# A change to a kernel

A Trainium2 kernel in raw Bass. Each change is traced through the code before it is run; then its result is given, and at the end why.

## The inputs

From the reference program:

~~~python
kernel_name = 'mk_xattn_ffn_d2_seqx_r4_04dcb5'
~~~

The reference program's inputs, by name, type and shape:

~~~text
x: float32 [1, 2048, 256]
ctx_768: float32 [1, 1601, 192]
L0_xattn_Wq: float32 [256, 512]
L0_xattn_Wk: float32 [192, 512]
L0_xattn_Wv: float32 [192, 512]
L0_xattn_Wo: float32 [512, 256]
L0_xattn_bo: float32 [256]
L0_ffn_W_exp: float32 [256, 1024]
L0_ffn_b_exp: float32 [1024]
L0_ffn_up_weights: float32 [10, 512, 2, 2]
L0_ffn_up_bias: float32 [1024]
L0_ffn_down_weights: float32 [10, 512, 2, 2]
L0_ffn_W_con: float32 [1024, 256]
L0_ffn_b_con: float32 [256]
L0_ffn_down_bias: float32 [256]
L1_xattn_Wq: float32 [256, 512]
L1_xattn_Wk: float32 [192, 512]
L1_xattn_Wv: float32 [192, 512]
L1_xattn_Wout: float32 [512, 256]
L1_xattn_bout: float32 [256]
L1_ffn_wqkv: float32 [2, 256, 1536]
L1_ffn_q_scale: float32 [2, 64]
L1_ffn_k_scale: float32 [2, 64]
L1_ffn_wo: float32 [2, 512, 256]
L1_ffn_ln_g: float32 [2, 256]
L1_ffn_ln_b: float32 [2, 256]
L1_ffn_w1: float32 [2, 256, 1364]
L1_ffn_b1: float32 [2, 1364]
L1_ffn_w2: float32 [2, 682, 256]
L1_ffn_b2: float32 [2, 256]
~~~

## The kernel

This version passes the check below. Parts that the changes do not touch are left out, as marked.

~~~python
import numpy as np
import concourse.bass as bass
from concourse import mybir
from contextlib import ExitStack
F32 = mybir.dt.float32
F32R = mybir.dt.float32r
BF16 = mybir.dt.bfloat16
ALU = mybir.AluOpType
ACT = mybir.ActivationFunctionType
AX = mybir.AxisListType
P = 128
NQ = 2048
D = 256
DT = D // P
NC_ = 1601
DC = 192
HEADS, DH = 8, 64
INNER = HEADS * DH
PAIRS = HEADS // 2
CH = 512
NCH = NQ // CH
KT = -(-NC_ // P)
LASTK = NC_ - (KT - 1) * P
EPS = 1e-5
HID0 = 4 * D
HT0 = HID0 // P
# ... lines 27 to 32 left out
NEG = -1e30
def key_rows(t):
    return P if t < KT - 1 else LASTK
# ... lines 36 to 47 left out
    def sb(self, name, shape, dt=F32):
        return self.stack.enter_context(self.nc.sbuf_tensor(f"{self.tag}_{name}", shape, dt))
    def ps(self, name, shape, dt=F32):
        return self.stack.enter_context(self.nc.psum_tensor(f"{self.tag}_{name}", shape, dt))
    def sem(self, name):
        self.sems.append(self.nc.alloc_semaphore(f"{self.tag}_{name}"))
        return self.sems[-1]
    def block(self):
        return self.stack.enter_context(self.nc.Block())
class Norm:
    def __init__(self, s, src, dst, ones_mean, eps, banks, source_ready=None):
        self.src, self.dst, self.ones_mean, self.eps, self.banks = src, dst, ones_mean, eps, banks
# ... lines 60 to 97 left out
    def square(self, act, c):
# ... lines 99 to 101 left out
        act.activation(self.sq[:, c % 2, :, :], self.dst[:, :, self.chunk(c)], ACT.Square).then_inc(self.squared, 1)
    def root(self, act, c):
# ... lines 104 to 106 left out
        act.activation(self.std[:, c % 2, :], self.var_ps[:, c % self.banks, :], ACT.Sqrt,
                       bias=self.eps[:, 0:1]).then_inc(self.std_done, 1)
# ... lines 109 to 113 left out
    def scale_all(self, pool):
        for c in range(NCH):
            pool.wait_ge(self.rstd_done, c + 1)
            pool.wait_ge(self.squared, c + 1)
            part = self.dst[:, :, self.chunk(c)]
            pool.tensor_tensor(part, part, self.rstd[:, c % 2:c % 2 + 1, :].broadcast_to([P, DT, CH]),
                               ALU.mult).then_inc(self.normed, 1)
def norm_phase(nc, tag, src, dst, ones_mean, eps):
    with Scope(nc, tag) as s:
        norm = Norm(s, src, dst, ones_mean, eps, 2)
        block = s.block()
        @block.tensor
        def _(pe):
            norm.mean(pe, 0)
            for c in range(1, NCH):
                norm.mean(pe, c)
                norm.variance(pe, c - 1)
            norm.variance(pe, NCH - 1)
        @block.scalar
        def _(act):
            for c in range(NCH):
                norm.square(act, c)
                norm.root(act, c)
        @block.vector
        def _(dve):
            norm.centre(dve, 0)
            for c in range(1, NCH):
                norm.centre(dve, c)
                norm.invert(dve, c - 1)
            norm.invert(dve, NCH - 1)
# ... lines 144 to 160 stand in the diff
        for g in range(TX // 4):
# ... lines 162 to 168 stand in the diff
            c, rest = divmod(n - lag, DT)
            return c if rest == 0 and 0 <= c < NCH else None
        block = s.block()
        @block.sync
# ... lines 173 to 178 stand in the diff
            pool.memset(ones_mean[:, :], 1.0 / D).then_inc(consts, 1)
            pool.memset(ones64[:, :], 1.0).then_inc(consts, 1)
            pool.memset(eps[:, :], EPS).then_inc(consts, 1)
            pool.wait_ge(ident_zero, 1)
            pool.affine_select(out=ident[:, :], in_=ident[:, :], compare_op=ALU.not_equal, fill=1.0,
                               base=0, pattern=[[-1, P]], channel_multiplier=1).then_inc(consts, 1)
            norm.scale_all(pool)
        @block.tensor
        def _(pe):
            pe.wait_ge(consts, 4)
            for n, (src, k, rows, tiles) in enumerate(groups):
# ... lines 190 to 196 stand in the diff
                    a = xin[:, t, k * P:k * P + rows] if src == "x" else cin[0:toks, t, k * P:k * P + rows]
                    last = pe.transpose(tp[0:rows, n % 4, j, 0:toks], a, ident[0:toks, 0:toks])
                last.then_inc(turned, 1)
                if due(n, 3) is not None:
                    norm.mean(pe, due(n, 3))
                if due(n, 5) is not None:
# ... lines 203 to 210 stand in the diff
        @block.vector
        def _(dve):
            for n, (src, k, rows, tiles) in enumerate(groups):
                dve.wait_ge(turned, n + 1)
                t0, toks = tiles[0][0] * P, sum(m for _, m in tiles)
                dst = resid if src == "x" else ctx_t
                dve.tensor_copy(dst[0:rows, k, t0:t0 + toks],
                                tp[0:rows, n % 4, :, :].rearrange("p j q -> p (j q)")[:, 0:toks]).then_inc(taken, 1)
                if due(n, 3) is not None:
                    norm.centre(dve, due(n, 3))
                if due(n, 6) is not None:
                    norm.invert(dve, due(n, 6))
KCOLS = [(0, CH), (CH, CH), (2 * CH, CH), (3 * CH, NC_ - 3 * CH)]
MCOLS = [(0, 400), (400, 400), (800, 400), (1199, 402)]
KEYW = NC_ + 1
# ... lines 226 to 231 stand in the diff
AHEAD = 3
MIDWAY = .5
KD_STEPS = (2, 2, 2, 1)
# ... lines 235 to 238 left out
def attention_order():
    units = lambda p, u: [("project", p, u, 0), ("split", p, u, 0)]
    query = lambda g: units(g // NCH, 4 + g % NCH) if g < CHUNKS else []
    maxima = lambda g: [("max", g, qt, j) for j in range(4) for qt in range(4)]
    def group(g):
        p, u = divmod(g - 1, NCH)
        keys = units(p + 1, u) if p + 1 < PAIRS else []
        m = maxima(g)
        out = m[:2] + keys[:1] + m[2:3] + keys[1:]
        if keys:
            out += [("half", p + 1, u, 0)] + m[3:4] + [("low", p + 1, u, 0)]
        else:
            out += m[3:4]
        q = query(g + 1)
        return out + m[4:12] + q[:1] + m[12:13] + q[1:] + m[13:] + [("gather", g, 0, 0)]
    def spread(few, many):
        out, left = [], list(few)
        for n, op in enumerate(many):
            while left and len(few) - len(left) <= n * len(few) / len(many):
# ... lines 258 to 271 stand in the diff
        stream += m[:1] + [("turn", g - 1, 0, 0)] * (g > 1) + m[1:]
        ends.append(len(stream))
    stream.append(("turn", CHUNKS - 1, 0, 0))
    ends.append(len(stream))
    sent = 0
    def fill(tiles):
        nonlocal sent
        g = int(tiles + AHEAD) // KT
        lo, hi = ([0] + ends + [ends[-1]])[min(g, len(ends)):][:2]
        while sent < lo + (hi - lo) * (tiles + AHEAD - g * KT) / KT and sent < len(stream):
# ... lines 282 to 286 left out
    for n in range(STEPS + 2):
        g, t = divmod(n, KT)
# ... lines 289 to 291 left out
        if t in VALUES_AFTER and (g or t > 1):
# ... lines 293 to 295 left out
            if valued % KT == 0:
                out.append(("evacuate", valued // KT - 1, 0, 0))
            fill(n + 1)
        if g and g < CHUNKS:
            if t == SUMS_AFTER:
                out.append(("sums", g - 1, 0, 0))
            if t in INVERT_AT:
                out.append(("invert", g - 1, INVERT_AT.index(t), 0))
            if t == DIVIDE_AT:
# ... lines 305 to 313 stand in the diff
        kd_hi = [s.sb(f"kd_hi{b}", [P, KEYW], F32R) for b in range(2)]
        kd_lo = [s.sb(f"kd_lo{b}", [P, KEYW], F32R) for b in range(2)]
        k_back = s.sb("k_back", [P, 2, CH])
        kd = s.sb("kd", [P, CH])
        v = s.sb("v", [P, KT, INNER])
        probs = s.sb("probs", [P, PBUFS, 2, CH])
        psum_p = s.sb("psum_p", [P, 2, 2, CH])
        av_sb = s.sb("av_sb", [P, 2, CH])
        s_sb = s.sb("s_sb", [P, 2, CH])
        o_sb = s.sb("o_sb", [P, 2, CH])
        shift = s.sb("shift", [P, 2, CH], F32R)
        ones_r = s.sb("ones_r", [P, P], F32R)
        mx = s.sb("mx", [P, 2, 8, 4])
        top = s.sb("top", [P, 2, 8])
        negmax_t = s.sb("negmax_t", [8, 2, P], F32R)
# ... lines 329 to 335 stand in the diff
        cast, k_copied, kd_made, kd_halved, kd_done = s.sem("cast"), s.sem("k_copied"), s.sem("kd_made"), s.sem("kd_halved"), s.sem("kd_done")
        topped, turned, shift_in = s.sem("topped"), s.sem("turned"), s.sem("shift_in")
        scored, exped, weighed, summed = s.sem("scored"), s.sem("exped"), s.sem("weighed"), s.sem("summed")
# ... lines 339 to 345 stand in the diff
        order = attention_order()
        units = {op[1:]: n for n, op in enumerate(op for op in order if op[0] == "project")}
        k_units = {op[1:]: n for n, op in enumerate(op for op in order if op[0] == "half")}
        slots, slot_reads, reads, kd_steps = {}, [], 0, 0
        reads_at, kd_at = {}, {}
        for op in order:
            if op[0] == "project":
                slots[op] = len(slot_reads)
                slot_reads.append(None)
            if op[0] == "split":
                here = slots[("project",) + op[1:]]
# ... lines 357 to 360 left out
                else:
                    reads += 1
                    slot_reads[here] = (ring_read, reads)
                    reads_at[("project",) + op[1:]] = reads
# ... lines 365 to 367 left out
            if op[0] in ("max", "turn"):
# ... lines 369 to 373 left out
        def adds_through(n):
            return n // KT * (KT - 1) + max(n % KT, 1)
        def k_block(u):
# ... lines 377 to 386 stand in the diff
                    sp.wait_ge(ring_read, reads_at[op])
                    for h in range(2):
                        sp.dma_start(shift[h * DH:h * DH + 1, g % 2, :].bitcast(F32).rearrange("a (t q) -> a t q", q=P),
                                     negmax_t[4 * h:4 * h + 4, g % 2, :].bitcast(F32)).then_inc(shift_in, 16)
                if kind == "divide":
                    p, c = divmod(g, NCH)
                    sp.wait_ge(outed, g + 1)
                    sp.dma_start(o_dram[p * P:(p + 1) * P, c * CH:(c + 1) * CH], o_sb[:, g % 2, :]).then_inc(o_stored[g % 2], 16)
            for i in range(2):
                sp.wait_ge(o_stored[i], 16 * CHUNKS // 2)
        @block.gpsimd
        def _(pool):
            pool.memset(shift[:, :, :].bitcast(F32), 0.0).then_inc(consts_set, 1)
            pool.memset(ones_r[:, :].bitcast(F32), 1.0).then_inc(consts_set, 1)
            for kind, n, _, _ in order:
                if kind == "scores":
                    g, t = divmod(n, KT)
                    if t == 0:
                        continue
                    rows = key_rows(t)
                    pool.wait_ge(exped, n + 1)
                    if t == 1:
                        if g >= 2:
                            pool.wait_ge(ring_full, slots[("sums", g - 2, 0, 0)] + 1)
                        a = probs[:, (n - 1) % PBUFS, :, :]
                    else:
                        pool.wait_ge(summed, adds_through(n) - 1)
# ... lines 414 to 423 stand in the diff
                    r = slots[op]
                    act.wait_ge(ring_full, r + 1)
                    if u < 4:
                        m = KCOLS[u][1]
                        if u < 3:
                            if (p, u) != (0, 0):
                                act.wait_ge(kd_made, kd_at[(p, u, 0)] - 2)
                            act.activation(k_back[:, u % 2, :], ring[:, r % RINGS, :], ACT.Copy).then_inc(k_copied, 1)
                        act.activation(k_hi[p % 2][:, k_block(u)], ring[:, r % RINGS, 0:m], ACT.Copy).then_inc(cast, 1)
                    else:
                        g = p * NCH + u - 4
                        act.activation(q_hi[g % QBUFS][:, :], ring[:, r % RINGS, :], ACT.Copy).then_inc(cast, 1)
                if kind == "half":
                    m = KCOLS[u][1]
# ... lines 438 to 446 stand in the diff
                    act.wait_ge(scored, n + 1)
                    if n >= PBUFS:
                        act.wait_ge(weighed, n - PBUFS + 1)
                        act.wait_ge(summed, adds_through(n - PBUFS))
                    act.activation(probs[0:rows, n % PBUFS, :, :], st[0:rows, n % 2, :, :], ACT.Exp,
                                   scale=DH ** -0.5).then_inc(exped, 1)
                if kind == "evacuate":
                    g = p
                    act.wait_ge(weighed, (g + 1) * KT)
                    if g >= 2:
                        act.wait_ge(outed, g - 1)
                    act.activation(av_sb[:, g % 2, :], av[:, :], ACT.Copy).then_inc(av_copied, 1)
                if kind == "sums":
                    g, r = p, slots[op]
                    act.wait_ge(ring_full, r + 1)
                    if g >= 2:
                        act.wait_ge(outed, g - 1)
                    act.activation(s_sb[:, g % 2, :], ring[:, r % RINGS, :], ACT.Copy).then_inc(sums_copied, 1)
        @block.vector
        def _(dve):
            for op in order:
                kind, p, u, t = op
                if kind == "split":
                    r = slots[("project", p, u, 0)]
                    bank = ring[:, r % RINGS, :]
                    dve.wait_ge(cast, units[(p, u, 0)] + 1)
                    if u < 4:
                        m = KCOLS[u][1]
                        first = min(m, BACK2)
                        if k_units[(p, u, 0)]:
                            dve.wait_ge(kd_done, k_units[(p, u, 0)])
                        if u == 0:
                            dve.tensor_copy(kd[:, 0:first], bank[:, 0:first]).then_inc(kd_made, 1)
# ... lines 480 to 483 left out
                        if m > first:
                            dve.wait_ge(k_copied, 3 * p + u + 1)
                            dve.tensor_tensor(kd[:, first:m], bank[:, first:m], k_back[:, u % 2, 0:m - first],
# ... lines 487 to 491 left out
                if kind == "low":
                    m = KCOLS[u][1]
# ... lines 494 to 496 left out
                if kind == "max":
# ... lines 498 to 500 left out
                    for h in range(2):
                        dve.wait_ge(ring_full, r + h + 1)
                        dve.reduce_max(mx[:, g % 2, 4 * h + u, t:t + 1], ring[:, (r + h) % RINGS, 0:MCOLS[t][1]],
                                       AX.X).then_inc(ring_read, 1)
                if kind == "gather":
                    g = p
                    dve.wait_ge(ring_read, reads_at[("max", g, 3, 3)])
                    if g >= 2:
                        dve.wait_ge(ring_full, slots[("turn", g - 2, 0, 0)] + 1)
                    dve.reduce_max(top[:, g % 2, :], mx[:, g % 2, :, :], AX.X).then_inc(topped, 1)
                if kind == "turn":
                    g, r = p, slots[op]
                    dve.wait_ge(ring_full, r + 1)
                    if g >= 2:
                        dve.wait_ge(shift_in, 32 * (g - 1))
                    dve.tensor_scalar(negmax_t[:, g % 2, :], ring[0:8, r % RINGS, 0:P], -1.0, None,
                                      ALU.mult).then_inc(ring_read, 1)
                if kind == "invert":
                    g, i = p, u
# ... lines 520 to 532 stand in the diff
            in_place = 0
            def ring_free(r):
                if r >= RINGS:
                    pe.wait_ge(*slot_reads[r - RINGS])
            for op in order:
# ... lines 538 to 567 stand in the diff
                    needed = max(units[(pair, n, 0)] + 1 for n in [4 + c] + list(range(min(t, 3) + 1)))
                    if needed > in_place:
                        in_place = needed
                        pe.wait_ge(cast, needed)
                    c0, m = MCOLS[t]
                    for h in range(2):
                        ring_free(r + h)
                        pe.matmul(ring[:, (r + h) % RINGS, 0:m], q_hi[g % QBUFS][halves[h], u * P:(u + 1) * P],
                                  k_hi[pair % 2][halves[h], c0:c0 + m], start=True, stop=True).then_inc(ring_full, 1)
                if kind == "turn":
                    ring_free(r)
                    pe.wait_ge(topped, p + 1)
                    pe.transpose(ring[0:8, r % RINGS, 0:P], top[:, p % 2, :], ident[:, :]).then_inc(ring_full, 1)
                if kind == "scores":
                    n = p
                    g, kt = divmod(n, KT)
                    pair = g // NCH
                    b = pair % 2
                    rows, keys = key_rows(kt), slice(kt * P, kt * P + key_rows(kt))
                    if n == 0:
                        pe.wait_ge(v_copied, KT)
                    if kt == 0:
                        pe.wait_ge(ring_read, reads_at[("project", pair, 4 + g % NCH, 0)])
# ... lines 591 to 595 left out
                    for i, (a, x) in enumerate(terms):
                        for h in range(2):
                            last = pe.matmul(st[0:rows, n % 2, h, :], a[halves[h], keys], x[halves[h], :],
# ... lines 599 to 606 left out
                if kind == "values":
                    n = p
                    g, kt = divmod(n, KT)
                    rows, pair = key_rows(kt), g // NCH
                    pe.wait_ge(exped, n + 1)
                    if kt == 0 and g:
                        pe.wait_ge(av_copied, g)
                    for h in range(2):
                        cols = slice((2 * pair + h) * DH, (2 * pair + h + 1) * DH)
# ... lines 616 to 618 left out
                if kind == "sums":
                    ring_free(r)
                    pe.wait_ge(summed, (p + 1) * (KT - 1))
# ... lines 622 to 624 left out
                    last.then_inc(ring_full, 1)
class Output:
    def __init__(self, s, o_dram, wo, bo, resid, banks):
        self.o_dram, self.wo, self.bo, self.resid, self.banks = o_dram, wo, bo, resid, banks
# ... lines 629 to 632 left out
        self.w_in = s.sem("o_w_in")
# ... lines 634 to 637 left out
    def load_chunk(self, sp, c):
        if c == 0:
            sp.dma_start(self.w[:, :, :], self.wo.rearrange("(k p) d -> p k d", p=P)).then_inc(self.w_in, 16)
        sp.dma_start(self.o[:, :, c * CH:(c + 1) * CH],
                     self.o_dram[:, c * CH:(c + 1) * CH].rearrange("(k p) q -> p k q", p=P)).then_inc(self.o_in[c], 16)
        if c == 0:
            sp.dma_start(self.bias[:, :], self.bo.rearrange("(k p) -> p k", p=P), allow_slow_non_contiguous=True).then_inc(self.bias_in, 16)
    def product(self, pe, i):
        n, k = divmod(i, PAIRS)
        c, m = divmod(n, DT)
        if i == 0:
            pe.wait_ge(self.w_in, 16)
# ... lines 650 to 653 left out
        last = pe.matmul(self.ps[:, n % self.banks, :], self.w[:, k, m * P:(m + 1) * P], self.o[:, k, c * CH:(c + 1) * CH],
                         start=k == 0, stop=k == PAIRS - 1)
        if k == PAIRS - 1:
            last.then_inc(self.made, 1)
    def add(self, dve, n):
# ... lines 659 to 662 left out
        part = self.resid[:, m, c * CH:(c + 1) * CH]
# ... lines 664 to 670 left out
        block = s.block()
        @block.sync
        def _(sp):
            for c in range(NCH):
                out.load_chunk(sp, c)
            constants.load(sp)
        @block.tensor
        def _(pe):
            per_chunk = DT * PAIRS
            for c in range(NCH + 1):
                for i in range(per_chunk):
                    if c < NCH:
                        out.product(pe, c * per_chunk + i)
                    if c and i == PAIRS:
                        norm.mean(pe, c - 1)
                if c:
                    norm.variance(pe, c - 1)
        @block.scalar
        def _(act):
            for c in range(NCH):
                norm.square(act, c)
                norm.root(act, c)
        @block.vector
        def _(dve):
            for c in range(NCH + 1):
                for m in range(DT):
                    if c < NCH:
                        out.add(dve, DT * c + m)
                    if m == 0 and c:
                        norm.centre(dve, c - 1)
                if c:
                    norm.invert(dve, c - 1)
            constants.convert_sel(dve)
        @block.gpsimd
        def _(pool):
            constants.convert_masks(pool)
            norm.scale_all(pool)
# ... lines 708 to 713 left out
def butterfly_phase(nc, a, ident, w_up, b_up, w_down, b_out, *attended):
    up_w, down_w = a["L0_ffn_up_weights"], a["L0_ffn_down_weights"]
    WD = D + 1
    ROWS = WITHIN * HT0
    with Scope(nc, "fold") as s:
# ... lines 719 to 722 left out
        rows = s.sb("rows", [ROWS, 2, P // 2, 4])
# ... lines 724 to 730 left out
        ring = s.ps("ring", [P, 4, CH])
# ... lines 732 to 734 left out
        ring_full, ring_read, kept, combined = s.sem("ring_full"), s.sem("ring_read"), s.sem("kept"), s.sem("combined")
# ... lines 736 to 739 left out
        block = s.block()
# ... lines 741 to 747 left out
        AHEAD = 16
# ... lines 749 to 771 left out
        def _(sp):
            slow = dict(allow_slow_non_contiguous=True)
            out.load_chunk(sp, 0)
            for d, w in enumerate((up_w, down_w)):
                sp.dma_start(rows[:, d, :, :], w[0:WITHIN].rearrange("s (t k) i j -> (s t) k (i j)", t=HT0)).then_inc(rows_in, 16)
            sp.dma_start(x[1][0][:, :, :], a["L0_ffn_W_con"].rearrange("(t p) d -> p t d", p=P)).then_inc(con_in, 16)
            for d, w in ((1, down_w), (0, up_w)):
                sp.dma_start(big[:, d, :, :], w[WITHIN:].rearrange("s (k p) i j -> (s k) p (i j)", p=P).rearrange("n p e -> p n e"),
                             **slow).then_inc(big_in, 16)
            sp.dma_start(exp[:, :, :], a["L0_ffn_W_exp"].rearrange("(k p) h -> p k h", p=P)).then_inc(exp_in, 16)
            sp.dma_start(pick[:, :, :], a["c_pick"]).then_inc(const_in, 16)
            out.load_chunk(sp, 1)
            sp.dma_start(perm[:, :, :], a["c_perm"]).then_inc(const_in, 16)
            sp.dma_start(x[0][1][:, :, D:WD], a["L0_ffn_b_exp"].rearrange("(t p a) -> p t a", p=P, a=1), **slow).then_inc(bias_in, 16)
            sp.dma_start(upb[:, :], a["L0_ffn_up_bias"].rearrange("(t p) -> p t", p=P), **slow).then_inc(bias_in, 16)
            for i, n in enumerate(("L0_ffn_b_con", "L0_ffn_down_bias")):
                sp.dma_start(biases[:, :, i], a[n].rearrange("(t p) -> p t", p=P), **slow).then_inc(bias_in, 16)
            for c in range(2, NCH):
                out.load_chunk(sp, c)
        @block.tensor
        def _(pe):
# ... lines 793 to 795 left out
            for n in range(IN):
# ... lines 797 to 799 left out
                last.then_inc(ring_full, 1)
# ... lines 801 to 812 left out
            done = AHEAD
            for n, item in enumerate(within):
# ... lines 815 to 825 left out
                src, _ = source(item)
                wd = WD if d == 0 else D
                pe.matmul(ring[:, r % 4, 0:wd], perm[:, st, :], src[:, t, :], start=True, stop=True).then_inc(ring_full, 1)
                for i in range(done, pieces_after(n)):
                    out.product(pe, i)
                done = pieces_after(n)
            for i in range(done, PIECES):
                out.product(pe, i)
            for n in range(IN):
                k, half = divmod(n, 2)
                pe.wait_ge(combined, len(items) if half else len(items) - 4)
# ... lines 837 to 841 left out
        def _(act):
            for m, item in enumerate(items):
                kind, d, st, t = item
                if m >= 4:
                    act.wait_ge(combined, m - 3)
                if m == 0:
                    act.wait_ge(con_in, 16)
                    act.wait_ge(big_in, 32)
                if kind == "within" and m == FIRST:
                    act.wait_ge(factor_done, 1)
                if done_before(item):
                    act.wait_ge(combined, done_before(item))
                elif d == 0:
                    act.wait_ge(ring_read, IN)
                    act.wait_ge(bias_in, 64)
                src, _ = source(item)
                wd = WD if d == 0 else D
                act.activation(tmp[:, m % 4, 0:wd], src[:, t, :], ACT.Copy, scale=factors(item)[0]).then_inc(kept, 1)
        @block.vector
        def _(dve):
            def combine(m, item):
                kind, d, st, t = item
                src, dst = source(item)
                wd = WD if d == 0 else D
                dve.wait_ge(kept, m + 1)
                if kind == "within":
                    n = m - FIRST
                    dve.wait_ge(ring_full, IN + n + 1)
# ... lines 870 to 878 left out
                dve.scalar_tensor_tensor(dst[:, t, :], partner, factors(item)[1], tmp[:, m % 4, 0:wd],
                                         ALU.mult, ALU.add).then_inc(combined, 1)
# ... lines 881 to 892 left out
            for m, item in enumerate(items):
                if m == 8:
                    for n in range(IN):
                        dve.wait_ge(ring_full, n + 1)
                        dve.tensor_copy(x[0][1][:, 2 * n:2 * n + 2, 0:D], ring[:, n, :].rearrange("p (t d) -> p t d", t=2)).then_inc(ring_read, 1)
                if m == 12:
                    dve.wait_ge(turned_done, 1)
                    for i in range(4):
                        dve.tensor_copy(sides[:, :, i, :], turned_w[:, i, :].rearrange("p (s t) -> p s t", t=HT0)).then_inc(sides_done, 1)
# ... lines 902 to 917 left out
            dve.tensor_tensor(b_up[:, :], x[0][0][:, :, D], upb[:, :], ALU.add)
            dve.tensor_tensor(b_out[:, :], biases[:, :, 0], biases[:, :, 1], ALU.add)
            for n in range(IN):
# ... lines 921 to 927 stand in the diff
        up_w = parts("up_w", [P, DT, HID0])
        down_w = parts("down_w", [P, HT0, D])
        x = parts("x", [P, 2, DT, CH])
        g = parts("g", [P, 2, HT0, CH])
# ... lines 932 to 934 left out
        made = s.sem("made")
        gelued = s.sem("gelued")
        out_done = s.sem("out_done")
# ... lines 938 to 946 stand in the diff
                pe.wait_ge(x_split, c + 1)
                for j in range(HT0):
                    if j == 2 and c >= 2:
                        norm.mean(pe, c - 2)
                    n = c * HT0 + j
                    if n >= 4:
                        pe.wait_ge(gelued, n - 3)
                    if c == 0 and j % 4 == 0:
                        pe.wait_ge(w_split, j // 4 + 1)
                    products = [(k, term) for k in range(DT) for term in TERMS]
                    for i, (k, (a, b)) in enumerate(products):
# ... lines 958 to 960 left out
            def down(c):
                for m in range(DT):
# ... lines 963 to 967 left out
                    if n == 0:
                        pe.wait_ge(w_split, 4)
                    products = [(j, term) for j in range(HT0) for term in TERMS]
                    for i, (j, (a, b)) in enumerate(products):
                        if m == 0 and i % len(TERMS) == 0:
                            pe.wait_ge(g_split, c * HT0 + j + 1)
# ... lines 974 to 985 left out
        def _(act):
            for n in range(NCH * HT0):
                c, j = divmod(n, HT0)
                act.wait_ge(made, n + 1)
                if n >= STAGED:
                    act.wait_ge(g_split, n - STAGED + 1)
                act.activation(gel[:, n % STAGED, :], hid[:, n % 4, :], ACT.Gelu, bias=b_up[:, j:j + 1]).then_inc(gelued, 1)
                if c >= 2 and j == HT0 // 2:
                    norm.square(act, c - 2)
                if c >= 2 and j == HT0 - 1:
                    norm.root(act, c - 2)
            for c in range(NCH - 2, NCH):
                norm.square(act, c)
                norm.root(act, c)
        @block.vector
        def _(dve):
            count = 0
            def split(dst, at, src, done):
                nonlocal count
                count += 1
                dve.tensor_copy(dst[0][at], src).then_inc(leading, 1)
                dve.wait_ge(leading, count)
                dve.tensor_tensor(dst[1][at], src, dst[0][at].bitcast(F32), ALU.subtract).then_inc(done, 1)
            def split_x(c):
                if c >= 2:
                    dve.wait_ge(made, (c - 1) * HT0)
                split(x, (slice(None), c % 2), hn[:, :, c * CH:(c + 1) * CH], x_split)
            def add(n):
                c, m = divmod(n, DT)
                dve.wait_ge(out_done, n + 1)
                part = resid[:, m, c * CH:(c + 1) * CH]
                dve.scalar_tensor_tensor(part, ps[:, m, :], b_out[:, m:m + 1], part, ALU.add, ALU.add).then_inc(added, 1)
            split_x(0)
            for i in range(2):
                half = (slice(None), slice(None), slice(i * CH, (i + 1) * CH))
                split(up_w, half, w_up[half], w_split)
            for c in range(NCH + 1):
                if c + 1 < NCH:
                    split_x(c + 1)
                for j in range(HT0):
# ... lines 1026 to 1031 left out
                    if c == 0 and j in (3, 6):
                        half = (slice(None), slice(j // 6 * HT0 // 2, (j // 6 + 1) * HT0 // 2))
# ... lines 1034 to 1044 left out
        def _(pool):
            norm.scale_all(pool)
# ... lines 1047 to 1049 left out
HALF = DH // 2
GROUP = 32
# ... lines 1052 to 1063 left out
def layer_phase(nc, tag, a, l, wqkv, y, y_mid, cst, ident, ones_mean, eps):
    with Scope(nc, tag) as s:
# ... lines 1066 to 1092 left out
        hn = s.sb("hn", [P, DT, CH])
# ... lines 1094 to 1098 left out
        ring = banks[:, 0:2, :]
# ... lines 1100 to 1102 left out
        sem = s.sem
        w_in, v_zero, table_in = sem("w_in"), sem("v_zero"), sem("table_in")
        ring_full, n2_full, st_full, tp_full, av_done = sem("ring_full"), sem("n2_full"), sem("st_full"), sem("tp_full"), sem("av_done")
        n2_part = sem("n2_part")
        raw_copied, squared, v_copied, norm_done = sem("raw_copied"), sem("squared"), sem("v_copied"), sem("norm_done")
        exped, pt_copied, o_copied = sem("exped"), sem("pt_copied"), sem("o_copied")
        clipped, rnormed, sin_done, qk_done = sem("clipped"), sem("rnormed"), sem("sin_done"), sem("qk_done")
        maxed, negged, inverted, p_normed, mid_done = sem("maxed"), sem("negged"), sem("inverted"), sem("p_normed"), sem("mid_done")
# ... lines 1111 to 1116 left out
        block = s.block()
        def st(u):
            at = 2 if u % 2 == 0 else 0
# ... lines 1120 to 1125 left out
        def ring_free(pe, c, pos):
            if pos < 2:
                if isinstance(c, int) and c == 0:
                    return
                pe.wait_ge(mid_done, DT * c + pos - 1)
            else:
                kind, n = RING_USES[pos - 2]
                sem, count = {"P": (squared, UNITS), "V": (v_copied, WPC), "B": (qk_done, UNITS)}[kind]
                pe.wait_ge(sem, count * c + n + 1)
# ... lines 1135 to 1147 left out
        def _(sp):
# ... lines 1149 to 1169 left out
            for c in range(NCH):
# ... lines 1171 to 1173 left out
                for j in range(UNITS):
# ... lines 1175 to 1177 left out
                    for r in range(0, P, HALF):
                        src = r + HALF if r % DH == 0 else r - HALF
# ... lines 1180 to 1185 left out
        def _(pe):
            def project(c, j):
# ... lines 1188 to 1214 left out
            def scores(c, u):
                w, m = divmod(u, PAIRS)
                first = isinstance(c, int) and c == 0
# ... lines 1218 to 1232 left out
            def turn(c, u):
# ... lines 1234 to 1330 left out
        def _(act):
# ... lines 1332 to 1338 left out
            def body(f, b):
# ... lines 1340 to 1364 left out
                for kind, n in MIDDLE:
# ... lines 1366 to 1371 left out
                    if kind == "E" and b is not None:
                        rows = hid_rows(n)
# ... lines 1374 to 1377 left out
                if f is not None:
                    first = isinstance(f, int) and f == 0
# ... lines 1380 to 1404 left out
        def _(dve):
# ... lines 1406 to 1410 left out
            def body(f, b):
# ... lines 1412 to 1433 left out
                    dve.scalar_tensor_tensor(inv_parts[:, :], inv_head[:, :].bitcast(F32), cst["low"][:, 0:1], norm,
                                             ALU.mult, ALU.add).then_inc(inv_split, 1)
# ... lines 1436 to 1462 left out
                if f is not None:
# ... lines 1464 to 1478 left out
                    for m in range(DT):
                        dve.wait_ge(ring_full, RING * f + RING_USES.index(("O", m)) + 1)
# ... lines 1481 to 1486 left out
            dve.wait_ge(w_in, 16 * NLOADS)
            iterations(dve, body)
        @block.gpsimd
        def _(pool):
            def body(f, b):
                if f is None:
                    return
                first = isinstance(f, int) and f == 0
# ... lines 1495 to 1499 left out
                for j in range(UNITS):
# ... lines 1501 to 1504 left out
                    pool.tensor_tensor(t_cos[:, j % 2, :], raw[:, j, :], table[:, 2 * i, :], ALU.mult).then_inc(cos_done, 1)
# ... lines 1506 to 1512 left out
def tables():
    t = np.arange(NQ, dtype=np.float32)
    half = np.arange(0, DH, 2, dtype=np.float32)
# ... lines 1516 to 1524 left out
    first = np.where((i < j) | (j < 0), NEG, 0.0).astype(np.float32)
# ... lines 1526 to 1530 left out
        for first in (0, GROUP // 2):
# ... lines 1532 to 1534 left out
    low = -(p % GROUP >= GROUP // 2).astype(np.float32).reshape(P, 1)
# ... lines 1536 to 1541 left out
class Constants:
# ... lines 1543 to 1547 left out
    def load(self, sp):
        sp.dma_start(self.sel_t[:, :, :], self.a["c_sel_t"]).then_inc(self.sel_in, 16)
        sp.dma_start(self.cst["low"][:, :], self.a["c_low"]).then_inc(self.loaded, 16)
# ... lines 1551 to 1554 left out
    def convert_masks(self, pool):
        pool.memset(self.y[:, :, 0:1], 0.0).then_inc(self.converted, 1)
        pool.memset(self.y_mid[:, :, 0:1], 0.0).then_inc(self.converted, 1)
        pool.tensor_copy(self.cst["ident_b"][:, :], self.cst["ident"][:, :]).then_inc(self.converted, 1)
# ... lines 1559 to 1577 left out
def store_phase(nc, a, b, ident, out):
    TX = NQ // P
    with Scope(nc, "store") as s:
# ... lines 1581 to 1587 left out
        block = s.block()
        @block.gpsimd
        def _(pool):
            for c in range(NCH):
                part = slice(c * CH, (c + 1) * CH)
                pool.tensor_tensor(y[:, :, part], a[:, :, part], b[:, :, part], ALU.add).then_inc(summed, 1)
        @block.tensor
        def _(pe):
            for n in range(TX // 2):
                pe.wait_ge(summed, n // 2 + 1)
                for j in range(2):
                    for k in range(DT):
                        t = 2 * n + j
                        last = pe.transpose(tp[:, n, j, k, :], y[:, k, t * P:(t + 1) * P], ident[:, :])
                last.then_inc(turned, 1)
        @block.vector
        def _(dve):
            for n in range(TX // 2):
                dve.wait_ge(turned, n + 1)
                dve.tensor_copy(o[:, 2 * n:2 * n + 2, :].rearrange("p j d -> p (j d)"),
                                tp[:, n, :, :, :].rearrange("p j k q -> p (j k q)")).then_inc(copied, 1)
        @block.sync
        def _(sp):
            ov = out.rearrange("b (t p) d -> p (b t) d", p=P)
            for n in range(4):
                sp.wait_ge(copied, 2 * (n + 1))
                sp.dma_start(ov[:, 4 * n:4 * n + 4, :], o[:, 4 * n:4 * n + 4, :]).then_inc(stored, 16)
            sp.wait_ge(stored, 64)
def transformer_kernel(nc, a, out):
    with Scope(nc, "all") as s:
        ident = s.sb("ident", [P, P])
        ones_mean = s.sb("ones_mean", [P, P])
        ones64 = s.sb("ones64", [P, DH])
        eps = s.sb("eps", [P, 1])
        resid = s.sb("resid", [P, DT, NQ])
        o_dram = nc.dram_tensor("o_scratch", (INNER, NQ), F32, kind="Internal").ap()
# ... lines 1624 to 1640 stand in the diff
        "L0_ffn_W_exp", "L0_ffn_b_exp", "L0_ffn_up_weights", "L0_ffn_up_bias", "L0_ffn_down_weights",
        "L0_ffn_W_con", "L0_ffn_b_con", "L0_ffn_down_bias",
        "L1_xattn_Wq", "L1_xattn_Wk", "L1_xattn_Wv", "L1_xattn_Wout", "L1_xattn_bout",
        "L1_ffn_wqkv", "L1_ffn_q_scale", "L1_ffn_k_scale", "L1_ffn_wo", "L1_ffn_ln_g", "L1_ffn_ln_b",
# ... lines 1645 to 1660 left out
~~~

## The check

Each version is built for the chip and then run in the instruction-level simulator with its race detector on. The run must end, and the outputs must be finite and agree with the reference within bounds. A version can fail by a data race, a semaphore race, a deadlock, NaN or inf, wrong values, a read of memory that it has not written, or a refusal by the build. The simulator fills memory that was never written with NaN and refuses most reads of bytes that still belong to an earlier tile.

## Change 1, to the kernel above

~~~diff
--- before.py
+++ after.py
@@ -144,17 +144,25 @@
         @block.gpsimd
         def _(pool):
             norm.scale_all(pool)
-def load_phase(nc, x, ctx, ident, ones_mean, ones64, eps, resid, ctx_t, hn):
+def load_attention_weights(eng, done, w, wv_sb, wq, wk, wv):
+    for dst, src in ((w[:, :, 0, :], wk), (wv_sb, wv)):
+        eng.dma_start(dst[:, 0, :], src[0:P, :]).then_inc(done, 16)
+        for h in range(2):
+            eng.dma_start(dst[h * DH:(h + 1) * DH, 1, :], src[P:DC, :]).then_inc(done, 16)
+    eng.dma_start(w[:, :, 1, :], wq.rearrange("(k p) n -> p k n", p=P)).then_inc(done, 16)
+    eng.wait_ge(done, 16 * 7)
+def load_phase(nc, x, ctx, ident, ones_mean, ones64, eps, resid, ctx_t, hn, *weights):
     xv = x.rearrange("b (t p) d -> p (b t) d", p=P)
     TX = NQ // P
     with Scope(nc, "load") as s:
         xin = s.sb("xin", [P, TX, D])
-        cin = s.sb("cin", [P, KT, DC])
+        cin = s.sb("cin", [P, KT, 2 * P])
         tp = s.ps("tp", [P, 4, 4, P])
         consts = s.sem("consts")
         ident_zero = s.sem("ident_zero")
         x_in = [s.sem(f"x_in{i}") for i in range(4)]
         c_in = s.sem("c_in")
+        w_in = s.sem("w_in")
         turned = s.sem("turned")
         taken = s.sem("taken")
         groups = []
@@ -162,7 +170,7 @@
             for k in range(DT):
                 groups.append(("x", k, P, [(4 * g + j, P) for j in range(4)]))
         for g in range(-(-KT // 4)):
-            for k, rows in ((0, P), (1, DC - P)):
+            for k, rows in ((0, P), (1, P)):
                 groups.append(("c", k, rows, [(t, key_rows(t)) for t in range(4 * g, min(4 * g + 4, KT))]))
         norm = Norm(s, resid, hn, ones_mean, eps, 2, (taken, lambda c: DT * (c + 1)))
         def due(n, lag):
@@ -173,6 +181,7 @@
         def _(sp):
             for i in range(4):
                 sp.dma_start(xin[:, 4 * i:4 * i + 4, :], xv[:, 4 * i:4 * i + 4, :]).then_inc(x_in[i], 16)
+            load_attention_weights(sp, w_in, *weights)
         @block.gpsimd
         def _(pool):
             pool.memset(ident[:, :], 0.0).then_inc(ident_zero, 1)
@@ -190,7 +199,7 @@
                 if src == "x":
                     pe.wait_ge(x_in[tiles[0][0] // 4], 16)
                 else:
-                    pe.wait_ge(c_in, 32)
+                    pe.wait_ge(c_in, 64)
                 if n >= 4:
                     pe.wait_ge(taken, n - 3)
                 for j, (t, toks) in enumerate(tiles):
@@ -203,8 +212,9 @@
                     norm.variance(pe, due(n, 5))
         @block.scalar
         def _(act):
-            act.dma_start(cin[:, 0:KT - 1, :], ctx[0, 0:(KT - 1) * P, :].rearrange("(t p) d -> p t d", p=P)).then_inc(c_in, 16)
-            act.dma_start(cin[0:LASTK, KT - 1, :], ctx[0, (KT - 1) * P:NC_, :]).then_inc(c_in, 16)
+            for at, dims in ((slice(0, DC), slice(0, DC)), (slice(DC, 2 * P), slice(P, DC))):
+                act.dma_start(cin[:, 0:KT - 1, at], ctx[0, 0:(KT - 1) * P, dims].rearrange("(t p) d -> p t d", p=P)).then_inc(c_in, 16)
+                act.dma_start(cin[0:LASTK, KT - 1, at], ctx[0, (KT - 1) * P:NC_, dims]).then_inc(c_in, 16)
             for c in range(NCH):
                 norm.square(act, c)
                 norm.root(act, c)
@@ -226,6 +236,7 @@
 BACK2 = 2 * P
 CHUNKS = PAIRS * NCH
 STEPS = CHUNKS * KT
+VPAIRS = -(-KT // 2)
 RINGS = 3
 QBUFS = 3
 PBUFS = 6
@@ -258,14 +269,16 @@
                 out.append(left.pop(0))
             out.append(op)
         return out + left
-    first = []
-    for op in [units(0, 4)] + [units(0, u) for u in range(4)]:
-        first += op
-        if op[0][2] < 4:
-            first += [("half", 0, op[0][2], 0), ("low", 0, op[0][2], 0)]
-    v_tiles = [("context", 0, t, 0) for t in range(KT)]
-    out = first + spread(v_tiles[:9] + query(1), maxima(0)) + [("gather", 0, 0, 0), v_tiles[9], ("turn", 0, 0, 0)]
-    out += v_tiles[10:]
+    first = units(0, 4)
+    for u in (0, 2):
+        first += [("project", 0, u, 0), ("project", 0, u + 1, 0)]
+        for i in (u, u + 1):
+            first += [("split", 0, i, 0), ("half", 0, i, 0), ("low", 0, i, 0)]
+    v_pairs = [("context", 0, n, 0) for n in range(VPAIRS)]
+    m, q = maxima(0), query(1)
+    out = first + spread(v_pairs[:5], m[:14]) + q[:1] + m[14:15] + q[1:] + m[15:]
+    out += [("gather", 0, 0, 0), v_pairs[5], ("turn", 0, 0, 0)]
+    out += v_pairs[6:]
     stream, ends = [], []
     for g in range(1, CHUNKS):
         m = group(g)
@@ -305,9 +318,8 @@
                 out.append(("divide", g - 1, 0, 0))
     g = CHUNKS - 1
     return out + [("sums", g, 0, 0)] + [("invert", g, i, 0) for i in range(4)] + [("divide", g, 0, 0)]
-def attention_phase(nc, tag, hn, ctx_t, wq, wk, wv, o_dram, ident, ones64):
+def attention_phase(nc, tag, hn, ctx_t, w, wv, o_dram, ident, ones64):
     with Scope(nc, tag) as s:
-        w = s.sb("w", [P, 2, 2, INNER])
         q_hi = [s.sb(f"q_hi{b}", [P, CH], F32R) for b in range(QBUFS)]
         q_lo = [s.sb(f"q_lo{b}", [P, CH], F32R) for b in range(QBUFS)]
         k_hi = [s.sb(f"k_hi{b}", [P, KEYW], F32R) for b in range(2)]
@@ -329,7 +341,6 @@
         st = s.ps("st", [P, 2, 2, CH])
         av = s.ps("av", [P, CH])
         ring = s.ps("ring", [P, RINGS, CH])
-        w_in, wv_in = s.sem("w_in"), s.sem("wv_in")
         consts_set = s.sem("consts_set")
         v_made, v_copied = s.sem("v_made"), s.sem("v_copied")
         ring_full, ring_read, sums_copied = s.sem("ring_full"), s.sem("ring_read"), s.sem("sums_copied")
@@ -339,7 +350,6 @@
         av_copied = s.sem("av_copied")
         inverted, outed = s.sem("inverted"), s.sem("outed")
         o_stored = [s.sem(f"o_stored{i}") for i in range(2)]
-        wv_sb = psum_p[:, 0, :, :]
         v_bank = lambda t: st[:, (t // 2) % 2, t % 2, :]
         halves = [slice(h * DH, (h + 1) * DH) for h in range(2)]
         block = s.block()
@@ -377,10 +387,6 @@
             return slice(KCOLS[u][0], sum(KCOLS[u]))
         @block.sync
         def _(sp):
-            for part in range(2):
-                weights = (wk, wq)[part]
-                for k, rows in enumerate((P, DC - P) if part == 0 else (P, P)):
-                    sp.dma_start(w[0:rows, k, part, :], weights[k * P:k * P + rows, :]).then_inc(w_in, 16)
             for op in order:
                 kind, g, _, _ = op
                 if kind == "turn":
@@ -414,10 +420,15 @@
                         a = psum_p[:, g % 2, :, :]
                     pool.tensor_tensor(psum_p[0:rows, g % 2, :, :], probs[0:rows, n % PBUFS, :, :], a[0:rows],
                                        ALU.add).then_inc(summed, 1)
+                if kind == "divide":
+                    g = n
+                    pool.wait_ge(inverted, 4 * (g + 1))
+                    pool.wait_ge(av_copied, g + 1)
+                    if g >= 2:
+                        pool.wait_ge(o_stored[g % 2], 16 * (g // 2))
+                    pool.tensor_tensor(o_sb[:, g % 2, :], av_sb[:, g % 2, :], s_sb[:, g % 2, :], ALU.mult).then_inc(outed, 1)
         @block.scalar
         def _(act):
-            act.dma_start(wv_sb[:, 0, :], wv[0:P, :]).then_inc(wv_in, 16)
-            act.dma_start(wv_sb[0:DC - P, 1, :], wv[P:DC, :]).then_inc(wv_in, 16)
             for op in order:
                 kind, p, u, _ = op
                 if kind == "project":
@@ -438,9 +449,10 @@
                     act.wait_ge(kd_made, kd_at[op[1:]])
                     act.activation(kd_hi[p % 2][:, k_block(u)], kd[:, 0:m], ACT.Copy).then_inc(kd_halved, 1)
                 if kind == "context":
-                    rows = key_rows(u)
-                    act.wait_ge(v_made, u + 1)
-                    act.activation(v[0:rows, u, :], v_bank(u)[0:rows], ACT.Copy).then_inc(v_copied, 1)
+                    for n in range(2 * u, min(2 * u + 2, KT)):
+                        rows = key_rows(n)
+                        act.wait_ge(v_made, n + 1)
+                        act.activation(v[0:rows, n, :], v_bank(n)[0:rows], ACT.Copy).then_inc(v_copied, 1)
                 if kind == "scores":
                     n = p
                     rows = key_rows(n % KT)
@@ -520,13 +532,6 @@
                     dve.wait_ge(sums_copied, g + 1)
                     part = s_sb[:, g % 2, i * P:(i + 1) * P]
                     dve.reciprocal(part, part).then_inc(inverted, 1)
-                if kind == "divide":
-                    g = p
-                    dve.wait_ge(inverted, 4 * (g + 1))
-                    dve.wait_ge(av_copied, g + 1)
-                    if g >= 2:
-                        dve.wait_ge(o_stored[g % 2], 16 * (g // 2))
-                    dve.tensor_tensor(o_sb[:, g % 2, :], av_sb[:, g % 2, :], s_sb[:, g % 2, :], ALU.mult).then_inc(outed, 1)
         @block.tensor
         def _(pe):
             pe.wait_ge(consts_set, 2)
@@ -538,30 +543,33 @@
                 kind, p, u, t = op
                 r = slots.get(op)
                 if kind == "context":
-                    rows = key_rows(u)
-                    if u == 0:
-                        pe.wait_ge(wv_in, 32)
+                    tiles = range(2 * u, min(2 * u + 2, KT))
+                    if u >= 2:
+                        pe.wait_ge(v_copied, 2 * u - 2)
+                    for n in tiles:
+                        keys = slice(n * P, n * P + key_rows(n))
+                        pe.matmul(v_bank(n)[0:key_rows(n)], ctx_t[:, 0, keys], wv[:, 0, :], start=True, stop=False)
+                    for i, n in enumerate(tiles):
+                        keys = slice(n * P, n * P + key_rows(n))
+                        pe.matmul(v_bank(n)[0:key_rows(n)], ctx_t[halves[i], 1, keys], wv[halves[i], 1, :],
+                                  start=False, stop=True).then_inc(v_made, 1)
+                if kind == "project":
+                    cols = slice(p * P, (p + 1) * P)
                     if u >= 4:
-                        pe.wait_ge(v_copied, u - 3)
-                    pe.matmul(v_bank(u)[0:rows], ctx_t[:, 0, u * P:u * P + rows], wv_sb[:, 0, :], start=True, stop=False)
-                    pe.matmul(v_bank(u)[0:rows], ctx_t[0:DC - P, 1, u * P:u * P + rows], wv_sb[0:DC - P, 1, :],
-                              start=False, stop=True).then_inc(v_made, 1)
-                if kind == "project":
-                    if r == 0:
-                        pe.wait_ge(w_in, 64)
-                    ring_free(r)
-                    cols = slice(p * P, (p + 1) * P)
-                    if u < 4:
-                        c0, m = KCOLS[u]
-                        pe.matmul(ring[:, r % RINGS, 0:m], w[:, 0, 0, cols], ctx_t[:, 0, c0:c0 + m], start=True, stop=False)
-                        last = pe.matmul(ring[:, r % RINGS, 0:m], w[0:DC - P, 1, 0, cols], ctx_t[0:DC - P, 1, c0:c0 + m],
-                                         start=False, stop=True)
-                    else:
+                        ring_free(r)
                         c0 = (u - 4) * CH
                         for k in range(DT):
                             last = pe.matmul(ring[:, r % RINGS, :], w[:, k, 1, cols], hn[:, k, c0:c0 + CH],
                                              start=k == 0, stop=k == DT - 1)
-                    last.then_inc(ring_full, 1)
+                        last.then_inc(ring_full, 1)
+                    elif p or u % 2 == 0:
+                        blocks = [(i, r + i, *KCOLS[u + i]) for i in range(1 if p else 2)]
+                        for i, at, c0, m in blocks:
+                            ring_free(at)
+                            pe.matmul(ring[:, at % RINGS, 0:m], w[:, 0, 0, cols], ctx_t[:, 0, c0:c0 + m], start=True, stop=False)
+                        for i, at, c0, m in blocks:
+                            pe.matmul(ring[:, at % RINGS, 0:m], w[halves[i], 1, 0, cols], ctx_t[halves[i], 1, c0:c0 + m],
+                                      start=False, stop=True).then_inc(ring_full, 1)
                 if kind == "max":
                     g = p
                     pair, c = divmod(g, NCH)
@@ -921,7 +929,7 @@
                 k, half = divmod(n, 2)
                 dve.wait_ge(out_done, n + 1)
                 dve.tensor_copy(w_up[:, k, half * CH:(half + 1) * CH], ring[:, n, :])
-def butterfly_ffn_phase(nc, hn, w_up, b_up, w_down, b_out, resid, ones_mean, eps):
+def butterfly_ffn_phase(nc, hn, w_up, b_up, w_down, b_out, resid, ones_mean, eps, *next_weights):
     STAGED = 4
     with Scope(nc, "ffn0") as s:
         parts = lambda name, shape: [s.sb(f"{name}_{n}", shape, F32R) for n in ("hi", "lo")]
@@ -938,9 +946,14 @@
         added = s.sem("added")
         leading = s.sem("leading")
         w_split, x_split, g_split = s.sem("w_split"), s.sem("x_split"), s.sem("g_split")
+        next_in = s.sem("next_in")
         norm = Norm(s, resid, hn, ones_mean, eps, 1, (added, lambda c: DT * (c + 1)))
         block = s.block()
         TERMS = ((0, 0), (1, 0), (0, 1))
+        @block.sync
+        def _(sp):
+            sp.wait_ge(w_split, 4)
+            load_attention_weights(sp, next_in, *next_weights)
         @block.tensor
         def _(pe):
             def up(c):
@@ -1624,17 +1637,20 @@
         with Scope(nc, "ctx") as s1:
             ctx_t = s1.sb("ctx_t", [P, 2, NC_ + 1])
             hn = s1.sb("hn", [P, DT, NQ])
-            load_phase(nc, a["x"], a["ctx_768"], ident, ones_mean, ones64, eps, resid, ctx_t, hn)
-            attention_phase(nc, "att0", hn, ctx_t, a["L0_xattn_Wq"], a["L0_xattn_Wk"], a["L0_xattn_Wv"], o_dram, ident, ones64)
             with Scope(nc, "bf") as s2:
                 w_up = s2.sb("w_up", [P, DT, HID0])
                 w_down = s2.sb("w_down", [P, HT0, D])
                 b_up = s2.sb("b_up", [P, HT0])
                 b_out = s2.sb("b_out", [P, DT])
+                att_w = w_up[:, :, :].rearrange("p k (i n) -> p k i n", i=2)
+                att_wv = w_down[:, 0:HT0 // 2, :].rearrange("p (k i) d -> p k (i d)", k=2)
+                att_in = lambda l: [a[f"L{l}_xattn_W{n}"] for n in "qkv"]
+                load_phase(nc, a["x"], a["ctx_768"], ident, ones_mean, ones64, eps, resid, ctx_t, hn, att_w, att_wv, *att_in(0))
+                attention_phase(nc, "att0", hn, ctx_t, att_w, att_wv, o_dram, ident, ones64)
                 butterfly_phase(nc, a, ident, w_up, b_up, w_down, b_out, o_dram, a["L0_xattn_Wo"], a["L0_xattn_bo"], resid)
                 norm_phase(nc, "ln1", resid, hn, ones_mean, eps)
-                butterfly_ffn_phase(nc, hn, w_up, b_up, w_down, b_out, resid, ones_mean, eps)
-            attention_phase(nc, "att1", hn, ctx_t, a["L1_xattn_Wq"], a["L1_xattn_Wk"], a["L1_xattn_Wv"], o_dram, ident, ones64)
+                butterfly_ffn_phase(nc, hn, w_up, b_up, w_down, b_out, resid, ones_mean, eps, att_w, att_wv, *att_in(1))
+                attention_phase(nc, "att1", hn, ctx_t, att_w, att_wv, o_dram, ident, ones64)
         y = gated_layers(nc, s, a, o_dram, resid, ident, ones_mean, eps)
         store_phase(nc, resid, y, ident, out)
 _INS = ["x", "ctx_768", "L0_xattn_Wq", "L0_xattn_Wk", "L0_xattn_Wv", "L0_xattn_Wo", "L0_xattn_bo",
~~~

### Trace

**Step 1. Hunks in order.**
- New `load_attention_weights`: seven DMAs, then a wait for 112.
- `load_phase`: `cin` widens to 256 columns, `w_in` is new, the second ctx group has 128 rows, `c_in` is awaited at 64, and ACT issues four ctx DMAs.
- `attention_order`: K projections come in pairs for pair 0, and V tiles in 7 pairs (`VPAIRS`).
- `attention_phase`: its own `w`, the `wv_sb` alias on `psum_p`, and `w_in`/`wv_in` go. `divide` moves from DVE to Pool.
- PE `context` and `project`: the 64-row remainder uses row halves.
- `butterfly_ffn_phase`: SP loads the next weights after `w_split` 4.
- Top level: `att_w`/`att_wv` alias `w_up`/`w_down`, with the `bf` scope opened earlier.

**Step 2. Shapes of the aliases.** `w_up` [128, 2, 1024] becomes [128, 2, 2, 512]. `w_down[:, 0:4, :]` becomes [128, 2, 512], since (i d) merges 2 x 256 contiguous elements. `att_in` yields q, k, v, matching `wq, wk, wv`. Wk and Wv take three DMAs each: rows 0..127, then rows 128..191 into partitions 0..63 and again into 64..127. Wq adds one. 7 x 16 = 112 equals `16 * 7`, and only the full total is used, so sharing one semaphore is harmless.

**Step 3. Duplicated context.** Are partitions 64..127 of `ctx_t[:, 1]` written? `cin` columns 128..191 hold dims 128..191, and columns 192..255 get `slice(P, DC)`, the same dims. The transpose of columns 128..255 gives both halves, and DVE copies `dst[0:rows]` with rows = 128. The last tile has 65 tokens in both `cin` DMAs and the transpose. Four DMAs give 64, which PE awaits. Columns 0..1600 are covered; `KCOLS[3]` = (1536, 65) stops there.

**Step 4. SBUF in attention, bytes per partition.** Outer: 512+512+256+4+16384 (`resid`)+12816 (`ctx_t`)+16384 (`hn`)+8192+8192+40 = 63292. Inner: q 12288, `k_hi` 12816, kd_hi/lo 25632, `k_back` 4096, `kd` 2048, `v` 26624, `probs` 24576, `psum_p` 8192, av/s/o 12288, `shift` 4096, `ones_r` 512, small ones 1344: 134512. The total is 197804, against about 208 KiB = 212992 that the Trainium skill's SBUF page gives as usable. It fits by 15 KB.

**Step 5. V tiles.** `v_bank(t)` is `st[:, (t//2)%2, t%2]`, one bank each.
- u=0: tiles 0 and 1 start in banks (0,0) and (0,1), each with start=True over K=128. Then halves[0] adds to tile 0 and halves[1] to tile 1.
- Does one start clear the other's bits? The skill's PSUM page limits the clearing to the bank written, and these banks differ. Row tiles in flight together also target different banks.
- u=2 waits `v_copied` 2, which covers tiles 0 and 1. u=6, tile 12 alone, waits 10, covering tile 8 in that bank.
- `v_made` rises in tile order, as matmuls complete in program order. ACT's loop makes 13 copies, matching `pe.wait_ge(v_copied, KT)`.

Both operands of halves[1] start at partition 64, so the row tile is consistent.

**Step 6. K pairs on the ring.** Slots: q 0, K0 1, K1 2, K2 3, K3 4. At u=0 PE fills slots 1 and 2; u=1 issues nothing. At u=2 it frees slots 3 and 4 against the reads of slots 0 and 1, both by earlier splits. `ring_full` climbs in slot order, one per stop matmul. For p ≥ 1 one block runs in halves[0].

**Step 7. Can ACT hang on the early project?** ACT project(0,0) gives `k_copied` 1 and cast 2. Project(0,1) waits `kd_at - 2`; with `KD_STEPS` (2,2,2,1) that is 2. The accumulation lines are left out, so this is the reading their names give. DVE split(0,0) needs only cast 2 and `k_copied` 1, both given, and reaches 2. ACT then copies K1, and half(0,0) follows, letting low(0,0) end. Split(0,1) waits `kd_done` 1 and brings `kd_made` to 4, which project(0,2) awaits before overwriting `k_back` buffer 0. Its last reader, split(0,1), is therefore finished. Project(0,3) has no such wait and no `k_back` write. No cycle arises.

**Step 8. Query 1 among the maxima.** Project takes slot s and max 14 takes s+1 and s+2. The split then precedes max 15, whose slot s+3 waits for slot s. DVE meets the split first, so the ring drains.

**Step 9. `divide` on Pool.** Operands `o_sb`, `av_sb`, `s_sb` are all SBUF, legal for GpSimd. The waits moved with it: `inverted` 4(g+1), `av_copied` g+1, `o_stored`. The `continue` at t=0 affects only scores entries. For g=0 it needs 4 reciprocals and one evacuation; for g=2 also `o_stored[0]` 16; for g=15, 64, 16 and `o_stored[1]` 112. `av_sb` and `s_sb` are rewritten only after `outed` g-1, meaning divide g-2 finished.

Does Pool now block a producer that it awaits? `sums` needs `summed` 12(g+1), and those adds precede divide(g) in the order. Invert also comes before it. Evacuate's exact place against `DIVIDE_AT` depends on constants left out, so that cannot be proved in full. DVE lost only waits belonging to the divide; invert keeps `sums_copied`.

**Step 10. Early weight load in ffn0.** Do the DMAs overwrite `w_up` or `w_down` while still read? `split` increments `w_split` on its second read, after the first completed through `leading`. Two up halves and the j=3 and j=6 down halves make 4. Matmuls read the split parts instead. SP waits for all 112 before att1. For att0, the load block awaits its seven DMAs before attention, and butterfly rewrites `w_up` only in a later phase.

**Step 11. `psum_p` without the alias.** The first write, at t=1, is a full 128-row add, so removing the weights there exposes no unwritten rows.

**Step 12. Weighing.** No printed line fails. The riskiest new access is the DMA into `w_up`/`w_down` during ffn0, closed by `sp.wait_ge(w_split, 4)`. Next is the pairwise accumulation, closed by separate banks. A small doubt stays on the unseen schedule constants for Pool's divide. The forecast is a pass.

Verdict before the run: it passes the check (chance of passing: 84 in 100).

### Result

The version passed the check.

## Why change 1 passed

A near version deadlocked:

~~~text
DeadlockException: Deadlock detected!
simulate(): machine quiescent with 53 timeline(s) still parked — deadlock:
  core 0 I-1083: parked on SemWait { wait: SyncWait { sync_type: semaphore, id: 101, ant_name: Some("att0_v_made"), wait_mode: sem_ge_imm, wait_value: Some(11), wait_reg: None }, receive_overhead_ns: 8 }
  core 0 I-2179: parked on SemWait { wait: SyncWait { sync_type: semaphore, id: 103, ant_name: Some("att0_ring_full"), wait_mode: sem_ge_imm, wait_value: Some(33), wait_reg: None }, receive_overhead_ns: 7 }
[cut]
~~~

From that version to this one:

~~~diff
--- before.py
+++ after.py
@@ -276,5 +276,7 @@
             first += [("split", 0, i, 0), ("half", 0, i, 0), ("low", 0, i, 0)]
     v_pairs = [("context", 0, n, 0) for n in range(VPAIRS)]
-    out = first + spread(v_pairs[:5] + query(1), maxima(0)) + [("gather", 0, 0, 0), v_pairs[5], ("turn", 0, 0, 0)]
+    m, q = maxima(0), query(1)
+    out = first + spread(v_pairs[:5], m[:14]) + q[:1] + m[14:15] + q[1:] + m[15:]
+    out += [("gather", 0, 0, 0), v_pairs[5], ("turn", 0, 0, 0)]
     out += v_pairs[6:]
     stream, ends = [], []
~~~

The most fragile place is where query 1 sits among the maxima of group 0. `RINGS = 3`, each `max` takes two slots, and DVE works in list order. A `project` slot s is freed only by its `split`, and slot s+3 needs it. So at most one `max` may stand between the two. `q[:1] + m[14:15] + q[1:] + m[15:]` ensures that: project takes 33, max 14 takes 34 and 35, and the split comes before 36 is needed.

The near version spread seven items over 16 maxima. By the rule in `spread`, the project landed before max 12 and the split before max 14. Project took slot 29, max 12 took 30 and 31, and max 13 needed 32. PE waited there for the read of slot 29. DVE stood at max 13, waiting `r + h + 1` = 33, ahead of the split. The message shows `att0_ring_full` at 33. `att0_v_made` at 11 fits ACT waiting for tile 10, which PE never reached. PE's own park is in the cut part.

In the old kernel 11 spread items put the project before max 14 and the split before max 15. The rule comes from the code, and the message's value agrees.

On a chip. No chip run of this version is shown, and a pass in the simulator leaves that open.

The trace in hindsight. The forecast was right. Step 8 decided it: it names slots s to s+3 and finds the split ahead of max 15, the exact condition that the near version broke, though without the numbers 33 to 36.

Step 7 names the right reader: "Its last reader, split(0,1)". Buffer 0 of `k_back` is read by split(0,0) with `u % 2` and then by split(0,1) with `(u - 1) % 2`; project(0,2) awaits `kd_made` 4, which split(0,1) brings, so the overwrite is safe.

Step 7's `kd_at` values rested on left-out lines, and step 9 left evacuate against `DIVIDE_AT` open. The pass settles both for the simulator: neither deadlocked. The byte sums of step 4, 63292 and 134512, recount correctly.

To carry over. When a list of operations feeding a small slot ring is respaced, number the slots and check that the operation freeing slot s comes, in the consumer's order, before the first consumer of slot s + `RINGS`. A spread by ratio can break this when only the count of spread items changes.
